# A change to a kernel

A Trainium2 kernel in raw Bass. Each change is traced through the code before it is run; then its result is given, and at the end why.

## The inputs

From the reference program:

~~~python
kernel_name = 'mk_vit_tower_d4_tok_img768_r4_85742b'
~~~

The reference program's inputs, by name, type and shape:

~~~text
x: float32 [64, 64, 64, 3]
L0_tok_W: float32 [768, 192]
L0_tok_b: float32 [192]
L0_tok_pos_emb: float32 [16, 192]
L0_attn_delay_weights: int32 [1, 192]
L0_attn_membrane_potentials: float32 [1, 192]
L0_attn_decay_constant: float32 []
L0_attn_Wq: float32 [192, 192]
L0_attn_Wk: float32 [192, 192]
L0_attn_Wv: float32 [192, 192]
L0_attn_Wo: float32 [192, 192]
L0_attn_bo: float32 [192]
L0_ffn_router_w: float32 [8, 192]
L0_ffn_router_b: float32 [8]
L0_ffn_expert_w: float32 [8, 192, 192]
L0_ffn_expert_b: float32 [8, 192]
L1_attn_Wqkv: float32 [576, 192]
L1_attn_Wproj: float32 [192, 192]
L1_attn_bproj: float32 [192]
L1_attn_s_q: float32 []
L1_attn_s_k: float32 []
L1_attn_s_v: float32 []
L1_attn_s_attn: float32 []
L1_attn_s_after: float32 []
L1_ffn_attn_q: float32 [4, 192, 768]
L1_ffn_attn_k: float32 [4, 192, 768]
L1_ffn_attn_v: float32 [4, 192, 768]
L1_ffn_attn_o: float32 [4, 768, 192]
L1_ffn_ffn_wi: float32 [4, 192, 768]
L1_ffn_ffn_wo: float32 [4, 768, 192]
L1_ffn_ln1: float32 [4, 192]
L1_ffn_ln2: float32 [4, 192]
L1_ffn_ln_f: float32 [192]
L1_ffn_rel_emb: float32 [32, 12]
L1_ffn_gate_w: float32 [2, 192, 8]
L1_ffn_moe_w1: float32 [2, 8, 192, 768]
L1_ffn_moe_w2: float32 [2, 8, 768, 192]
L2_attn_Wq: float32 [192, 192]
L2_attn_bq: float32 [192]
L2_attn_Wk: float32 [192, 192]
L2_attn_bk: float32 [192]
L2_attn_Wv: float32 [192, 192]
L2_attn_bv: float32 [192]
L2_attn_Wo: float32 [192, 192]
L2_attn_bo: float32 [192]
L2_ffn_Wr: float32 [16, 192]
L2_ffn_W1: float32 [16, 192, 768]
L2_ffn_b1: float32 [16, 768]
L2_ffn_W2: float32 [16, 768, 192]
L2_ffn_b2: float32 [16, 192]
L3_attn_wq: float32 [192, 192]
L3_attn_bq: float32 [192]
L3_attn_wk: float32 [192, 192]
L3_attn_bk: float32 [192]
L3_attn_wv: float32 [192, 192]
L3_attn_bv: float32 [192]
L3_attn_wo: float32 [192, 192]
L3_attn_bo: float32 [192]
L3_ffn_router_w: float32 [16, 192]
L3_ffn_w1: float32 [192, 3072]
L3_ffn_w2: float32 [3072, 192]
~~~

## The kernel

This version passes the check below. Parts that the changes do not touch are left out, as marked.

~~~python
from contextlib import ExitStack
import concourse.bass as bass
from concourse import mybir
import numpy as np
ALU = mybir.AluOpType
ACT = mybir.ActivationFunctionType
F32 = mybir.dt.float32
BF16 = mybir.dt.bfloat16
I32 = mybir.dt.int32
U32 = mybir.dt.uint32
AX_X = mybir.AxisListType.X
P = 128
BATCH, SEQ, DIM = 64, 16, 192
TOK = BATCH * SEQ
NT = TOK // P
CH = 96
HALF = 512
REST = DIM - P
SPLIT = 768 + 384
PATCH_CHUNKS = 8
FF = 768
FC = FF // P
# ... lines 23 to 25 left out
ROUND = 1.5 * 2.0 ** 23
S_RING, PT_RING, O_RING, P_RING = 3, 2, 3, 3
QUAD = 32
QUADS = P // QUAD
X_SLOTS, W_SLOTS, O_SLOTS = 3, 4, 3
ROW = DIM + REST + 2
C_TOKEN, C_SECOND = DIM + REST, DIM + REST + 1
# ... lines 33 to 45 left out
def allocate(nc, ctx):
    k = Kern()
    k.nc = nc
    def sb(name, shape, dt=F32):
        return ctx.enter_context(nc.sbuf_tensor(name, shape, dt))
    def sem(name):
        return ctx.enter_context(nc.semaphore(name))
    k.bank = [ctx.enter_context(nc.psum_tensor(f"bank{i}", [P, HALF], F32)) for i in range(8)]
    k.h = sb("h", [P, NT, DIM])
    k.z = sb("z", [P, NT, DIM])
    k.rows = sb("rows", [P, NT, ROW])
    k.xn = k.rows[:, :, 0:DIM]
    k.blank = sb("blank", [P, ROW])
    k.xTs = sb("xT", [P, 2, TOK])
# ... lines 60 to 73 left out
    k.before = [sb(f"before{n}", [P, n_e, n_e]) for n, n_e in enumerate((8, 16, 16))]
# ... lines 75 to 83 left out
    k.wrs = sb("wr", [P, 2, 16])
# ... lines 85 to 91 left out
    k.iota = sb("iota", [P, NB_MAX])
    k.sel = sb("sel", [P, 2, NT, 16])
    k.selb = sb("selb", [P, NT * 16], BF16)
    k.base = sb("base", [P, NT, 16])
    k.picked = sb("picked", [P, 2, NT, 16])
    k.plan = sb("plan", [P, 4, 16])
    k.place = sb("place", [P, 2, NT])
    k.place_i = sb("place_i", [P, 2, NT], U32)
# ... lines 100 to 107 left out
    k.w1s = [sb("w1_0", [P, 2 * FF])]
# ... lines 109 to 146 left out
def issue_loads(sp, k, loads, earlier=0):
# ... lines 148 to 153 left out
    def link(ins, n=1):
        count[0] += 1
        ins.then_inc(sem, 1)
        eng.wait_ge(sem, count[0])
# ... lines 158 to 287 left out
def attention_phase(k, units, width, dim, units_per_bank, heads_in, score, masks, value, ctx_out, prep=None,
                    loads=()):
# ... lines 290 to 375 left out
def out_projection_phase(k, tiles, chunks, rows, ctx, w, dst, bias, loads=()):
    nc = k.nc
    per_bank = min(chunks, 3)
    nb = chunks // per_bank
# ... lines 380 to 430 left out
    sa, pr, ptb = k.sa, k.pr, k.ptb
# ... lines 432 to 543 left out
def narrow_heads_attention(k, qT, kx, vx, near, ctxT, wo, dst, rest, loads=()):
# ... lines 545 to 566 left out
    compact_attention_phase(k, score, near.unsqueeze(1).broadcast_to([P, HEADS, QUAD]), value, ctx_copies, project,
                            dst, rest, loads, spread=False)
def rope_projection_phase(k, w, biases, rope, qT, kT, kx, vx, loads=()):
# ... lines 570 to 730 left out
def router_phase(k, n_e, top, norm, before, has_bias, want_T, loads=(), sparse=False, split=False, part=None):
# ... lines 732 to 736 left out
    with nc.Block(no_gpsimd_drain=True) as block:
# ... lines 738 to 741 left out
        def _(pe):
# ... lines 743 to 747 left out
            if sparse:
                pe.wait_ge(k.chosen, 1)
# ... lines 750 to 752 left out
                mm.then_inc(k.counted, 1)
# ... lines 754 to 757 left out
                mm.then_inc(k.counted, 1)
# ... lines 759 to 765 left out
        def _(act):
            act.wait_ge(k.std_in, 1)
            act.activation(ex, ex, ACT.Exp).then_inc(k.std_out, 1)
# ... lines 769 to 783 left out
def choose_experts(k, dve, link, n_e, top, norm, before, part, count_bank, rank_bank, sparse=True):
# ... lines 785 to 792 left out
    earlier = before[:].unsqueeze(1).broadcast_to(full)
# ... lines 794 to 800 left out
    if sparse:
        dve.tensor_scalar(k.selb[:, 0:NT * n_e].rearrange("p (t e) -> p t e", e=n_e), cw, float(top), None,
                          ALU.is_lt).then_inc(k.chosen, 1)
# ... lines 804 to 818 left out
    if sparse:
        dve.wait_ge(k.normed, 1)
        for c in range(2):
            link(dve.tensor_tensor(k.picked[:, c, :, 0:n_e], k.sel[:, c, :, 0:n_e], cw, ALU.mult))
            link(dve.tensor_reduce(k.gate[:, c, :], k.picked[:, c, :, 0:n_e], AX_X, ALU.add))
def plan_blocks(k, dve, link, n_e, before, part, count_bank, rank_bank):
    nb = blocks_for(n_e)
    used, first, end = (k.plan[:, i, 0:n_e] for i in range(3))
    dve.wait_ge(k.counted, 1)
    link(dve.tensor_scalar(used, count_bank[:, 0:n_e], 1.0 / P, (P - 1.0) / (2 * P), ALU.mult, ALU.add))
    link(dve.tensor_scalar(used, used, ROUND, None, ALU.add))
    link(dve.tensor_scalar(used, used, -ROUND, None, ALU.add))
# ... lines 831 to 847 stand in the diff
                           k.iota[:, 0:nb].unsqueeze(2).broadcast_to([P, nb, n_e]), ALU.is_le))
    mine, last = k.owner[:, 1:nb + 1], k.owner[:, 0:nb]
    source = k.source_f[:, 0:nb]
    link(dve.tensor_reduce(mine, passed, AX_X, ALU.add))
    link(dve.tensor_scalar(mine, mine, float(n_e - 1), None, ALU.min))
    link(dve.tensor_tensor(k.same[:, 0:nb], mine, last, ALU.is_equal))
# ... lines 854 to 859 stand in the diff
                            bass.IndirectOffsetOnAxis(ap=k.source[:, b:b + 1], axis=0),
                            bounds_check=weights.shape[0] - 1, oob_is_err=False
                            ).then_inc(k.expert_loaded[i % W_SLOTS], 16)
def send_rows(pool, k):
    for c in range(2):
        for t in range(NT):
            pool.indirect_dma_start(k.rows_in, bass.IndirectOffsetOnAxis(ap=k.place_i[:, c, t:t + 1], axis=0),
                                    k.rows[:, t, :], None).then_inc(k.sent, 16)
    pool.wait_ge(k.sent, 16 * 2 * NT)
def expert_blocks_phase(k, n_e, func, dst, weights, use_b1=False, send=False, bias=False, scale=None,
                        started=False, loads=()):
    nc = k.nc
    nb = blocks_for(n_e)
    halves = [slice(o * REST, (o + 1) * REST) for o in range(2)]
# ... lines 874 to 877 left out
    with nc.Block(no_gpsimd_drain=True) as block:
        @block.sync
        def _(sp):
            if send:
                sp.wait_ge(k.owner_known, 1)
            for b in range(X_SLOTS if started else 0, nb):
# ... lines 884 to 887 left out
                if 0 <= b - X_SLOTS < len(loads):
                    sp.dma_start(*loads[b - X_SLOTS]).then_inc(k.loaded, 16)
            sp.wait_ge(k.loaded, 16 * len(loads))
# ... lines 891 to 899 left out
        def _(pool):
# ... lines 901 to 914 left out
            for s in range(W_SLOTS):
                pool.wait_ge(k.expert_loaded[s], 16 * fills(nb - 1 - (nb - 1 - s) % W_SLOTS, W_SLOTS))
# ... lines 917 to 920 left out
        def _(pe):
            def turn(b):
                if fills(b, X_SLOTS) > 0:
                    pe.wait_ge(k.x_loaded[b % X_SLOTS], 16 * fills(b, X_SLOTS))
                if b >= 2:
                    pe.wait_ge(k.rows_copied, b - 1)
                for c in range(2):
                    mm = pe.transpose(k.bank[b % 2][:, c * P:(c + 1) * P],
                                      k.xg[b % X_SLOTS][:, c * P:(c + 1) * P], k.ident[:])
                mm.then_inc(k.rows_turned, 1)
            def first(b):
                w = k.ew[b % W_SLOTS]
                pe.wait_ge(k.rows_copied, b + 1)
                if fills(b, W_SLOTS) > 0:
                    pe.wait_ge(k.expert_loaded[b % W_SLOTS], 16 * fills(b, W_SLOTS))
                if b >= 2:
                    pe.wait_ge(k.hid_step, b - 1)
                for m in range(FC):
                    pe.matmul(hidden(b, m % 2)[:, m // 2 * P:(m // 2 + 1) * P], w[:, m * P:(m + 1) * P],
                              k.xgT[b % 2][:, 0, :], start=(m < 2), stop=False)
                for m in range(FC):
                    half = halves[m % 2]
                    mm = pe.matmul(hidden(b, m % 2)[:, m // 2 * P:(m // 2 + 1) * P],
                                   w[half, FF + m // 2 * P:FF + (m // 2 + 1) * P], k.xgT[b % 2][half, 1, :],
                                   start=False, stop=(m >= FC - 2))
                    if m >= FC - 2:
                        mm.then_inc(k.l1_done, 1)
            def second(b):
                w = k.ew[b % W_SLOTS]
                pe.wait_ge(k.hid_step, b + 1)
# ... lines 951 to 972 left out
        def _(act):
            for b in range(nb):
# ... lines 975 to 977 left out
                if use_b1:
                    for m in range(FC):
                        ins = act.activation(k.hg[b % 2][:, m, :], hidden(b, m % 2)[:, m // 2 * P:(m // 2 + 1) * P], func,
                                             bias=k.ew[b % W_SLOTS][:, EXPERT + m:EXPERT + m + 1])
                else:
                    for o in range(2):
                        ins = act.activation(k.hg[b % 2][:, o:FC:2, :],
# ... lines 985 to 1025 left out
def linear_experts_phase(k, w, n_e, loads=()):
    pairs = n_e // 2
# ... lines 1028 to 1064 left out
def hidden_phase(k, n_e, func, dst, expert, groups=((0, 1, 2, 3, 4, 5),), weighted=True, use_b1=False, loads=()):
# ... lines 1066 to 1068 left out
    units = 2 * slots
    n_g = len(groups)
    per_bank = min(n_g, 2)
    banks = 4 * (n_g // per_bank)
# ... lines 1073 to 1075 left out
    def first(pe, r, u):
        s, n = u // 2, u % 2
        if n == 0:
            pe.wait_ge(k.w_loaded[s], 16 + 16 * n_loads * r)
        for m in range(FC):
            g = (r * units + u) * FC + m
            pe.wait_ge(k.hid_step, g + 1)
            for c in range(2):
                mm = pe.matmul(k.bank[(u * FC + m) % 4][:], k.w1[s][:, c, m * P:(m + 1) * P],
                               k.xT[:, c, n * HALF:(n + 1) * HALF], start=(c == 0), stop=(c == 1))
            mm.then_inc(k.l1_done, 1)
    def second(pe, r, u):
# ... lines 1088 to 1100 left out
    with nc.Block(no_gpsimd_drain=True) as block:
# ... lines 1102 to 1129 left out
        def _(act):
            act.sem_inc(k.hid_step, 4)
            def body(r):
                for u in range(units):
                    act.wait_ge(k.acc_step, (r * units + u + 1) * unit_steps)
                    for m in range(FC):
# ... lines 1136 to 1139 left out
                        else:
                            ins = act.activation(k.hT[u % 2][:, m, :], src, func)
# ... lines 1142 to 1148 left out
        def _(dve):
            dve.sem_inc(k.acc_step, start)
            def body(r):
                for u in range(units):
                    for t in range(4):
                        tile = 4 * (u % 2) + t
                        for b in range(n_g // per_bank):
                            i = t * (n_g // per_bank) + b
                            dve.wait_ge(k.l2_done, (r * units + u) * banks + i + 1)
                            for j in range(per_bank):
# ... lines 1159 to 1162 left out
                                if weighted:
                                    col = (slots * r + u // 2) * n_g + b * per_bank + j
                                    ins = dve.scalar_tensor_tensor(out, src, k.cw[:, tile, bass.ds(col, 1)], out,
                                                                   ALU.mult, ALU.add)
                                else:
                                    ins = dve.tensor_tensor(out, src, out, ALU.add)
# ... lines 1169 to 1175 left out
def quant_projection_phase(k, w, qi, ki, qx, vx, loads=()):
    jobs = [(which, m, n) for which in range(2) for m in range(2) for n in range(2)]
    total = len(jobs) + NT // 2
    def place(i):
# ... lines 1180 to 1183 left out
    with k.nc.Block(no_gpsimd_drain=True) as block:
# ... lines 1185 to 1206 left out
        def _(dve):
            link = chain(dve, k.dve_step)
            link(dve.reciprocal(k.rscal[:], k.scal[:, 0:6]))
            for i in range(total):
                bank, rows, cols, col, _ = place(i)
# ... lines 1212 to 1221 left out
        def _(pool):
            pool.memset(vx[:], 0.0).then_inc(k.cleared, 1)
            pool.wait_ge(k.cleared, 1)
            for i in range(total):
                _, rows, cols, _, dst = place(i)
                pool.wait_ge(k.quant_a, i + 1)
                if dst is not None:
                    ins = pool.tensor_scalar(dst, k.tmp[i % 2][0:rows, 1, 0:cols], -ROUND, None, ALU.add)
                else:
                    for j in range(2):
# ... lines 1232 to 1234 left out
                        ins = pool.tensor_scalar(out, src, -ROUND, None, ALU.add)
# ... lines 1236 to 1245 left out
def quant_attention_phase(k, ki, qx, vx, near, wo, dst, rest):
# ... lines 1247 to 1259 left out
    with nc.Block(no_gpsimd_drain=True) as block:
# ... lines 1261 to 1297 left out
        def _(act):
            act.wait_ge(k.half_sum, 1)
            for t in range(NT):
# ... lines 1301 to 1309 left out
                for j in range(2):
                    ins = act.activation(attb[t % 2][quadrant(j), :, quadrant(j)], k.xr[t % 2][quadrant(j)], ACT.Identity,
# ... lines 1312 to 1314 left out
        def _(dve):
# ... lines 1316 to 1324 left out
            for s in range(NT + 2):
                t = s
                if t < NT:
                    x = k.xr[t % 2]
                    dve.wait_ge(k.exp_done, t + 1)
# ... lines 1330 to 1340 left out
                    if t >= 2:
                        dve.wait_ge(k.pv_done, t - 1)
                    for j in range(2, QUADS):
                        ins = dve.tensor_scalar(attb[t % 2][quadrant(j), :, quadrant(j)], x[quadrant(j)], -ROUND, None,
                                                ALU.add)
                    ins.then_inc(k.spread, 1)
                t = s - 1
                if 0 <= t < NT:
                    o = k.octx[t % 2]
                    dve.wait_ge(k.pv_done, t + 1)
                    if t >= 2:
                        dve.wait_ge(k.ctx_copied, t - 1)
# ... lines 1353 to 1355 left out
                if t >= 0:
                    dve.wait_ge(k.projected, t + 1)
                    dve.wait_ge(k.residual, t + 1)
                    dve.tensor_tensor(dst[:, t, :], p_bank(t), dst[:, t, :], ALU.add).then_inc(k.added, 1)
        @block.gpsimd
        def _(pool):
# ... lines 1362 to 1364 left out
            for t in range(NT):
# ... lines 1366 to 1370 left out
                if t >= 2:
                    pool.wait_ge(k.projected, t - 1)
                pool.tensor_scalar(k.ctxT[t % 2][:].rearrange("p c q -> p (c q)"), o[:], -ROUND,
                                   k.scal[:, C_SAFTER:C_SAFTER + 1], ALU.add, ALU.mult).then_inc(k.ctx_copied, 1)
    end_phase(k)
def t5_bias_phase(k, bias16):
    with k.nc.Block(no_gpsimd_drain=True) as block:
        @block.vector
        def _(dve):
            for half in range(2):
                cols = slice(half * SEQ, (half + 1) * SEQ)
# ... lines 1382 to 1384 left out
def t5_pair_phase(k, a_layer, b_layer, buf, z, loads):
    nc = k.nc
    units = 2 * NT
    pairs = [(k.bank[2 * i], k.bank[2 * i + 1]) for i in range(3)]
    score_bank, turn_bank = k.bank[6], k.bank[7]
    halves = [slice(o * REST, (o + 1) * REST) for o in range(2)]
    eps = 1e-6
    def layer(u):
        return (a_layer, b_layer)[u // NT]
    def tile(u):
        return z[:, u % NT, :]
    def turned_second(u):
        return buf.xb[u % 2][:] if u < NT else k.xTs[:, :, (u - NT) * P:(u - NT + 1) * P]
# ... lines 1398 to 1401 left out
    with nc.Block(no_gpsimd_drain=True) as block:
# ... lines 1403 to 1406 left out
        def _(pe):
            def features(pair, w, x):
                for m in range(FC):
                    pe.matmul(pair[m % 2][:, even(m)], w[:, m * P:(m + 1) * P], x[:, 0, :], start=(m < 2), stop=False)
                for m in range(FC):
                    half = halves[m % 2]
                    mm = pe.matmul(pair[m % 2][:, even(m)], w[half, FF + m // 2 * P:FF + (m // 2 + 1) * P],
                                   x[half, 1, :], start=False, stop=(m >= FC - 2))
                return mm
            def turn(u):
# ... lines 1417 to 1438 stand in the diff
                    for o in range(2):
# ... lines 1440 to 1445 stand in the diff
                    if w >= 1:
                        pe.wait_ge(k.ffn_out, w)
                    for m in range(FC):
                        for j in range(QUADS):
                            rows = slice(j * QUAD, (j + 1) * QUAD)
                            mm = pe.matmul(score_bank[rows, m * 2 * QUAD:(m + 1) * 2 * QUAD], buf.qT[u % 2][:, m, rows],
                                           buf.kx[u % 2][:, m, :, rows], start=True, stop=True)
                    mm.then_inc(k.scores, 1)
                if 0 <= w < NT:
                    pe.wait_ge(k.second_kept, w + 1)
                    features(pairs[0], layer(w).wi, buf.xb[w % 2]).then_inc(k.l1_done, 1)
                if 0 <= a < units:
                    pe.wait_ge(k.spread, a + 1)
                    pe.wait_ge(k.v_kept_a, min(s + 1, units))
                    pe.wait_ge(k.v_kept_v, min(s + 1, units))
                    banks = pairs[1] + pairs[2]
                    for m in range(FC):
                        for o in range(2):
                            for j in range(QUADS):
                                rows = slice(j * QUAD, (j + 1) * QUAD)
                                mm = pe.matmul(banks[j][64 * o:64 * o + 64, m * QUAD:(m + 1) * QUAD],
# ... lines 1467 to 1479 stand in the diff
                    else:
                        pe.wait_ge(k.ffn_out, w)
                    if w < NT:
                        pe.wait_ge(k.relu_a, w + 1)
                        pe.wait_ge(k.relu_v, w + 1)
                        for m in range(FC):
                            mm = pe.matmul(score_bank[:, 0:DIM], buf.hT[w % 2][:, m, :], layer(w).wo2[:, m, :],
# ... lines 1487 to 1505 stand in the diff
                return act.activation(buf.junk[:, which, u % 2, :], tile(u), ACT.Square, accum_out=buf.ssq[:, which, u:u + 1])
            def keep_turned(dst, weights):
                for c in range(2):
                    ins = act.activation(dst[:, c, :], turn_bank[:, c * P:(c + 1) * P], ACT.Copy, scale=weights[:, c:c + 1])
                return ins
            for u in range(2):
# ... lines 1512 to 1517 stand in the diff
                    act.wait_ge(k.q_made, u + 1)
                    if u >= 2:
                        act.wait_ge(k.scores, u - 1)
# ... lines 1521 to 1582 stand in the diff
                    dve.wait_ge(k.projected, w + 1)
                    dve.tensor_tensor(tile(w), turn_bank[:, 0:DIM], tile(w), ALU.add).then_inc(k.added, 1)
                    norm(w, 1, k.scaled_second, k.normed_second)
                if u < units:
                    dve.wait_ge(k.k_made, u + 1)
                    if u >= 2:
                        dve.wait_ge(k.scores, u - 1)
                    else:
                        dve.wait_ge(k.cleared, 2 * u + 2)
# ... lines 1592 to 1599 stand in the diff
                        dve.wait_ge(k.pv_done, u - 1)
                    dve.tensor_copy(buf.v[u % 2][:, FF // 2:FF], pairs[2][1][:, 0:FF // 2]).then_inc(k.v_kept_v, 1)
                    dve.wait_ge(k.scores, u + 1)
                    if u >= 2:
                        dve.wait_ge(k.exp_done, u - 1)
                    sa = buf.sa[u % 2]
                    dve.tensor_tensor(sa[:], score_bank[:, 0:HEADS * QUAD].rearrange("p (h q) -> p h q", q=QUAD),
                                      k.t5_bias[:], ALU.add).then_inc(k.biased, 1)
                    dve.wait_ge(k.biased, u + 1)
                    dve.tensor_reduce(buf.nmax[:, u % 2, :], sa[:], AX_X, ALU.max).then_inc(k.max_done, 1)
                if 0 <= w < NT:
                    dve.wait_ge(k.l1_done, w + 1)
                    if w >= 2:
                        dve.wait_ge(k.l2_done, w - 1)
                    dve.tensor_scalar(buf.hT[w % 2][:, 1:FC:2, :], three(pairs[0][1]), 0.0, None,
                                      ALU.max).then_inc(k.relu_v, 1)
                if u < units:
                    pr = buf.pr[u % 2]
                    dve.wait_ge(k.exp_done, u + 1)
                    dve.tensor_reduce(buf.rsum[:, u % 2, :], pr[:], AX_X, ALU.add).then_inc(k.summed, 1)
# ... lines 1620 to 1622 left out
                    if u >= 2:
                        dve.wait_ge(k.pv_done, u - 1)
                    dve.transpose(buf.ptb[u % 2][:], pr[:]).then_inc(k.spread, 1)
                if w >= 0:
                    dve.wait_ge(k.l2_done, w + 1)
                    if w < NT:
                        ins = dve.tensor_tensor(tile(w), score_bank[:, 0:DIM], tile(w), ALU.add)
                    else:
                        ins = dve.tensor_copy(k.logits[:, w - NT, 0:8], score_bank[:, 0:8])
                    ins.then_inc(k.ffn_out, 1)
        @block.gpsimd
        def _(pool):
            per_head = [P, HEADS, QUAD]
            link = chain(pool, k.pool_step)
            def double(u, which, squared, scaled, doubled):
                root = buf.rstd[:, which, u:u + 1]
                pool.wait_ge(squared, u + 1)
                link(pool.tensor_scalar(root, buf.ssq[:, which, u:u + 1], 1.0 / DIM, eps, ALU.mult, ALU.add))
                pool.tensor_tensor(root, root, buf.power[:], ALU.pow).then_inc(scaled, 1)
                pool.wait_ge(scaled, u + 1)
# ... lines 1643 to 1650 stand in the diff
                    pool.wait_ge(k.cleared, 2 * i + o + 1)
            for s in range(units + 2):
# ... lines 1653 to 1660 stand in the diff
                    pool.tensor_tensor(sa[:], sa[:], buf.nmax[:, u % 2, :].unsqueeze(2).broadcast_to(per_head),
                                       ALU.subtract).then_inc(k.shifted, 1)
                    pool.wait_ge(k.inverted, u + 1)
                    pool.tensor_tensor(pr[:], pr[:], buf.rinv[:, u % 2, :].unsqueeze(2).broadcast_to(per_head),
                                       ALU.mult).then_inc(k.normalised, 1)
    end_phase(k)
def t5_choice_phase(k, part, weights, loads):
    nc = k.nc
    n_e, nb = 8, blocks_for(8)
    halves = [slice(o * REST, (o + 1) * REST) for o in range(2)]
    with nc.Block(no_gpsimd_drain=True) as block:
        @block.sync
        def _(sp):
            for dst, src in loads:
                sp.dma_start(dst, src).then_inc(k.loaded, 16)
# ... lines 1676 to 1680 left out
                sp.wait_ge(k.x_loaded[i], 16)
            sp.wait_ge(k.loaded, 16 * len(loads))
# ... lines 1683 to 1711 stand in the diff
                    i = 4 * n + t
                    if i >= 4:
                        pe.wait_ge(k.acc_step, i - 3)
                    for m in range(FC):
# ... lines 1716 to 1722 stand in the diff
                               start=(t == 0), stop=(t == NT - 1))
            mm.then_inc(k.counted, 1)
            width = NT * n_e
            for s in range(NT):
# ... lines 1727 to 1734 stand in the diff
        def _(act):
            act.wait_ge(k.std_in, 1)
            act.activation(k.ex[:, :, 0:n_e], k.ex[:, :, 0:n_e], ACT.Exp).then_inc(k.std_out, 1)
            for n in range(2):
                for m in range(FC):
                    i = n * FC + m
                    act.wait_ge(k.l1_done, i + 1)
                    act.activation(k.hT[n][:, m, :], k.bank[i % 4][:], ACT.Relu).then_inc(k.hid_step, 1)
# ... lines 1743 to 1750 left out
def build(nc, a, out, stop=99):
    with ExitStack() as ctx:
# ... lines 1753 to 1760 left out
        def tensor(stack, name, shape, dt=F32):
            return stack.enter_context(nc.sbuf_tensor(name, shape, dt))
# ... lines 1763 to 1775 left out
        def expert_slots(w1, w2, b1, base=0):
# ... lines 1777 to 1836 left out
        with stage() as st:
# ... lines 1838 to 1841 left out
            wo = tensor(st, "l1_wo", [P, 2, DIM])
# ... lines 1843 to 1854 left out
            quant_attention_phase(k, ki, qx, vx, near01[:], wo, k.h, k.bias)
        if stop <= 3:
            return store(k, out)
        with stage() as st:
            k.t5_bias = tensor(st, "t5_bias", [P, HEADS, QUAD])
            bias16 = tensor(st, "bias16", [P, HEADS, SEQ])
            one, two = Kern(), Kern()
            one.qkv = k.wA[:, 0:3 * SPLIT].rearrange("p (w n) -> p w n", w=3)
            two.qkv = tensor(st, "t5_qkv", [P, 3, SPLIT])
            one.wi, two.wi = tensor(st, "t5_wi", [P, SPLIT]), k.w1s[0][:, 0:SPLIT]
            one.wo2, two.wo2 = tensor(st, "t5_wo2", [P, FC, DIM]), k.w2[0]
            one.wo, two.wo = (tensor(st, f"t5_wo{i}", [P, FC, DIM]) for i in range(2))
# ... lines 1867 to 1878 stand in the diff
            with nc.Fori(0, 2) as r:
                with stage() as sub:
# ... lines 1881 to 1883 left out
                    buf.xa, buf.xb = ring("xa", [P, 2, P]), ring("xb", [P, 2, P])
                    buf.qT, buf.kx, buf.v = ring("qT", [P, FC, P]), ring("kx", [P, FC, 2, P]), ring("v", [P, FF])
                    buf.sa, buf.pr, buf.ptb = (ring(name, [P, HEADS, QUAD]) for name in ("sa", "pr", "ptb"))
                    buf.ctx, buf.hT = ring("ctx", [P, FC, P]), ring("hT", [P, FC, P])
                    buf.power = tensor(sub, "t5_power", [P, 1])
                    buf.junk = tensor(sub, "t5_junk", [P, 2, 2, DIM])
                    buf.ssq, buf.rstd = (tensor(sub, f"t5_{name}", [P, 2, 2 * NT]) for name in ("ssq", "rstd"))
# ... lines 1891 to 1897 stand in the diff
                    k.hT = [tensor(sub, f"t5_hidden{i}", [P, FC, HALF]) for i in range(2)]
                    k.rank_a = tensor(sub, "t5_ra", [P, NT * 64])
# ... lines 1900 to 1907 left out
        for level in (2, 3):
            with stage() as st:
# ... lines 1910 to 1913 left out
                wo = tensor(st, f"l{level}_wo", [CH, 2, DIM])
# ... lines 1915 to 1986 left out
    return np.repeat(v, P, axis=0)
def columns(v):
    return np.asarray(v).reshape(2, CH).T
def lay_out(i):
# ... lines 1991 to 2025 left out
    for n_e in (8, 16):
        nb = blocks_for(n_e)
# ... lines 2028 to 2046 left out
    q = np.arange(SEQ)
    rel = q[None, :] - q[:, None]
    dist = np.abs(rel)
# ... lines 2050 to 2056 stand in the diff
    a["t5_wi"] = np.stack([split_columns(i["L1_ffn_ffn_wi"][l], P) for l in layers])
    a["t5_wo2"] = np.stack([hidden_major(i["L1_ffn_ffn_wo"][l]) for l in layers])
    a["t5_ln1"] = np.stack([twice(i["L1_ffn_ln1"][l]) for l in layers])
    a["t5_ln2s"] = np.stack([twice(i["L1_ffn_ln2"][l]) for l in layers])
    a["t5_lnf"] = rows(i["L1_ffn_ln_f"])
    a["t5_gate"] = np.stack([split_rows(i["L1_ffn_gate_w"][m]) for m in range(2)])
    a["t5_moe"] = np.concatenate([np.concatenate([split_columns(w1, P), hidden_major(w2).reshape(P, -1)], axis=1)
                                  for w1, w2 in zip(i["L1_ffn_moe_w1"].reshape(16, DIM, FF),
                                                    i["L1_ffn_moe_w2"].reshape(16, FF, DIM))])
# ... lines 2066 to 2078 left out
    cols = []
# ... lines 2080 to 2098 left out
~~~

## The check

Each version is built for the chip and then run in the instruction-level simulator with its race detector on. The run must end, and the outputs must be finite and agree with the reference within bounds. A version can fail by a data race, a semaphore race, a deadlock, NaN or inf, wrong values, a read of memory that it has not written, or a refusal by the build. The simulator fills memory that was never written with NaN and refuses most reads of bytes that still belong to an earlier tile.

## Change 1, to the kernel above

~~~diff
--- before.py
+++ after.py
@@ -831,17 +831,6 @@
     square = k.rank_a[:, 0:n_e * n_e].rearrange("p (e f) -> p e f", f=n_e)
     link(dve.tensor_tensor(square, used.unsqueeze(1).broadcast_to([P, n_e, n_e]), before[:], ALU.mult))
     link(dve.tensor_reduce(first, square, AX_X, ALU.add))
-    dve.wait_ge(k.counted, 2)
-    base = k.base[:, :, 0:n_e]
-    link(dve.scalar_tensor_tensor(base, first.unsqueeze(1).broadcast_to([P, NT, n_e]), float(P),
-                                  rank_bank[:, 0:NT * n_e].rearrange("p (t e) -> p t e", e=n_e), ALU.mult, ALU.add))
-    for c in range(2):
-        link(dve.tensor_tensor(k.picked[:, c, :, 0:n_e], k.sel[:, c, :, 0:n_e], base, ALU.mult))
-        link(dve.tensor_reduce(k.place[:, c, :], k.picked[:, c, :, 0:n_e], AX_X, ALU.add))
-    link(dve.tensor_tensor(k.picked[:, 0, :, 0:n_e], k.sel[:, 1, :, 0:n_e],
-                           k.iota[:, 0:n_e].unsqueeze(1).broadcast_to([P, NT, n_e]), ALU.mult))
-    link(dve.tensor_reduce(k.rows[:, :, C_SECOND], k.picked[:, 0, :, 0:n_e], AX_X, ALU.add))
-    dve.tensor_copy(k.place_i[:], k.place[:]).then_inc(k.chosen, 1)
     link(dve.tensor_tensor(end, first, used, ALU.add))
     passed = k.rank_b[:, 0:nb * n_e].rearrange("p (b e) -> p b e", e=n_e)
     link(dve.tensor_tensor(passed, end.unsqueeze(1).broadcast_to([P, nb, n_e]),
@@ -854,6 +843,17 @@
     link(dve.tensor_scalar(source, mine, float(P), part, ALU.mult, ALU.add))
     link(dve.tensor_tensor(k.same[:, 0:nb], k.same[:, 0:nb], k.cont[0 if n_e == 8 else 1][:], ALU.mult))
     dve.tensor_tensor(k.source[:, 0:nb], source, k.same[:, 0:nb], ALU.add).then_inc(k.chosen, 1)
+    dve.wait_ge(k.counted, 2)
+    base = k.base[:, :, 0:n_e]
+    link(dve.scalar_tensor_tensor(base, first.unsqueeze(1).broadcast_to([P, NT, n_e]), float(P),
+                                  rank_bank[:, 0:NT * n_e].rearrange("p (t e) -> p t e", e=n_e), ALU.mult, ALU.add))
+    for c in range(2):
+        link(dve.tensor_tensor(k.picked[:, c, :, 0:n_e], k.sel[:, c, :, 0:n_e], base, ALU.mult))
+        link(dve.tensor_reduce(k.place[:, c, :], k.picked[:, c, :, 0:n_e], AX_X, ALU.add))
+    link(dve.tensor_tensor(k.picked[:, 0, :, 0:n_e], k.sel[:, 1, :, 0:n_e],
+                           k.iota[:, 0:n_e].unsqueeze(1).broadcast_to([P, NT, n_e]), ALU.mult))
+    link(dve.tensor_reduce(k.rows[:, :, C_SECOND], k.picked[:, 0, :, 0:n_e], AX_X, ALU.add))
+    dve.tensor_copy(k.place_i[:], k.place[:]).then_inc(k.chosen, 1)
 def fetch_expert(pool, k, i, nb, weights):
     b = sorted_block(i, nb)
     pool.indirect_dma_start(k.ew[i % W_SLOTS][:, 0:weights.shape[1]], None, weights,
@@ -1417,22 +1417,31 @@
                 pe.transpose(turn_bank[:, 0:P], k.rows[:, u % NT, 0:P], k.ident[:])
                 return pe.transpose(turn_bank[:, P:2 * P], k.rows[:, u % NT, P:C_TOKEN], k.ident[:])
             for s in range(-1, units + 2):
-                u, a, w = s, s - 1, s - 2
+                u, a, w, n = s, s - 1, s - 2, s + 1
                 if 0 <= u < units:
                     qkv, x = layer(u).qkv, buf.xa[u % 2]
+                    if u == NT:
+                        pe.wait_ge(k.loaded, 16 * len(loads))
                     pe.wait_ge(k.first_kept, u + 1)
-                    if w >= 1 and w - 1 < NT:
-                        pe.wait_ge(k.relu_a, w)
-                        pe.wait_ge(k.relu_v, w)
                     features(pairs[0], qkv[:, 0, :], x).then_inc(k.q_made, 1)
-                    if u >= 2:
-                        pe.wait_ge(k.ctx_copied, u - 1)
+                if 0 <= w < units:
+                    pe.wait_ge(k.ctx_copied, w + 1)
+                    for m in range(FC):
+                        mm = pe.matmul(turn_bank[:, 0:DIM], buf.ctx[w % 2][:, m, :], layer(w).wo[:, m, :],
+                                       start=(m == 0), stop=(m == FC - 1))
+                    mm.then_inc(k.projected, 1)
+                if 0 <= u < units:
                     features(pairs[1], qkv[:, 1, :], x).then_inc(k.k_made, 1)
-                if 0 <= w < units:
-                    pe.wait_ge(k.normed_second, w + 1)
-                    pe.wait_ge(k.doubled_second, w + 1)
-                    turn(w).then_inc(k.turned_second, 1)
+                if n < units:
+                    pe.wait_ge(k.normed_first, n + 1)
+                    pe.wait_ge(k.doubled_first, n + 1)
+                    if w >= 0:
+                        pe.wait_ge(k.added, w + 1)
+                    turn(n).then_inc(k.turned_first, 1)
                 if 0 <= u < units:
+                    if u == 1:
+                        pe.wait_ge(k.v_kept_a, 1)
+                        pe.wait_ge(k.v_kept_v, 1)
                     for o in range(2):
                         pe.matmul(pairs[2][o][:, 0:FF // 2], x[:, 0, :], qkv[:, 2, o * FF // 2:(o + 1) * FF // 2],
                                   start=True, stop=False)
@@ -1440,6 +1449,13 @@
                         mm = pe.matmul(pairs[2][o][:, 0:FF // 2], x[halves[o], 1, :], qkv[halves[o], 2, FF:SPLIT],
                                        start=False, stop=True)
                     mm.then_inc(k.v_made, 1)
+                if 0 <= w < units:
+                    pe.wait_ge(k.normed_second, w + 1)
+                    pe.wait_ge(k.doubled_second, w + 1)
+                    if n < units:
+                        pe.wait_ge(k.first_kept, n + 1)
+                    turn(w).then_inc(k.turned_second, 1)
+                if 0 <= u < units:
                     pe.wait_ge(k.q_kept, u + 1)
                     pe.wait_ge(k.k_kept_a, u + 1)
                     pe.wait_ge(k.k_kept_v, u + 1)
@@ -1467,13 +1483,6 @@
                                                buf.v[a % 2][rows, (2 * m + o) * 64:(2 * m + o + 1) * 64],
                                                buf.ptb[a % 2][rows, 2 * m + o, :], start=True, stop=True)
                     mm.then_inc(k.pv_done, 1)
-                n = s + 1
-                if n < units:
-                    pe.wait_ge(k.normed_first, n + 1)
-                    pe.wait_ge(k.doubled_first, n + 1)
-                    if w >= 0:
-                        pe.wait_ge(k.second_kept, w + 1)
-                    turn(n).then_inc(k.turned_first, 1)
                 if 0 <= w < units:
                     if u < units:
                         pe.wait_ge(k.biased, u + 1)
@@ -1487,19 +1496,10 @@
                                            start=(m == 0), stop=(m == FC - 1))
                     else:
                         pe.wait_ge(k.second_kept, w + 1)
-                        if w == NT:
-                            pe.wait_ge(k.loaded, 16 * len(loads))
-                        x = turned_second(w)
-                        pe.matmul(score_bank[:, 0:8], x[:, 0, :], k.wrs[:, 0, 0:8], start=True, stop=False)
-                        mm = pe.matmul(score_bank[:, 0:8], x[0:REST, 1, :], k.wrs[0:REST, 1, 0:8], start=False, stop=True)
+                        x2 = turned_second(w)
+                        pe.matmul(score_bank[:, 0:8], x2[:, 0, :], k.wrs[:, 0, 0:8], start=True, stop=False)
+                        mm = pe.matmul(score_bank[:, 0:8], x2[0:REST, 1, :], k.wrs[0:REST, 1, 0:8], start=False, stop=True)
                     mm.then_inc(k.l2_done, 1)
-                if 0 <= a < units:
-                    pe.wait_ge(k.ctx_copied, a + 1)
-                    pe.wait_ge(k.first_kept, min(s + 2, units))
-                    for m in range(FC):
-                        mm = pe.matmul(turn_bank[:, 0:DIM], buf.ctx[a % 2][:, m, :], layer(a).wo[:, m, :],
-                                       start=(m == 0), stop=(m == FC - 1))
-                    mm.then_inc(k.projected, 1)
         @block.scalar
         def _(act):
             def square(u, which):
@@ -1512,6 +1512,15 @@
                 square(u, 0).then_inc(k.squared_first, 1)
             act.wait_ge(k.turned_first, 1)
             keep_turned(buf.xa[0], layer(0).ln1).then_inc(k.first_kept, 1)
+            def keep_context(a):
+                act.wait_ge(k.pv_done, a + 1)
+                if a >= 2:
+                    act.wait_ge(k.projected, a - 1)
+                banks = pairs[1] + pairs[2]
+                for j in range(QUADS):
+                    ins = act.activation(buf.ctx[a % 2][:, :, j * QUAD:(j + 1) * QUAD],
+                                         banks[j][:, 0:FC * QUAD].rearrange("p (m q) -> p m q", q=QUAD), ACT.Copy)
+                ins.then_inc(k.ctx_copied, 1)
             for s in range(units + 2):
                 u, a, w, n = s, s - 1, s - 2, s + 1
                 if u < units:
@@ -1521,62 +1530,59 @@
                     for o in range(2):
                         ins = act.activation(buf.qT[u % 2][:, o:FC:2, :], three(pairs[0][o]), ACT.Copy)
                     ins.then_inc(k.q_kept, 1)
+                if 0 <= w < units:
+                    act.wait_ge(k.added, w + 1)
+                    square(w, 1).then_inc(k.squared_second, 1)
+                if u < units:
                     act.wait_ge(k.k_made, u + 1)
                     if u < 2:
                         act.wait_ge(k.cleared, 2 * u + 2)
                     for o in range(2):
                         ins = act.activation(buf.kx[u % 2][halves[o], 0:FC:2, o, :], three(pairs[1][0])[halves[o]], ACT.Copy)
                     ins.then_inc(k.k_kept_a, 1)
-                if 0 <= w < units:
-                    act.wait_ge(k.turned_second, w + 1)
-                    if 2 <= w < NT:
-                        act.wait_ge(k.l1_done, w - 1)
-                    if w == NT:
+                if n < units:
+                    act.wait_ge(k.turned_first, n + 1)
+                    if n >= 2:
+                        act.wait_ge(k.v_made, n - 1)
+                    if n == NT:
                         act.wait_ge(k.loaded, 16 * len(loads))
-                    keep_turned(turned_second(w), layer(w).ln2).then_inc(k.second_kept, 1)
+                    keep_turned(buf.xa[n % 2], layer(n).ln1).then_inc(k.first_kept, 1)
+                if n + 1 < units:
+                    if n + 1 >= NT:
+                        act.wait_ge(k.ffn_out, n + 2 - NT)
+                    square(n + 1, 0).then_inc(k.squared_first, 1)
                 if u < units:
                     act.wait_ge(k.v_made, u + 1)
                     if u >= 2:
                         act.wait_ge(k.pv_done, u - 1)
                     act.activation(buf.v[u % 2][:, 0:FF // 2], pairs[2][0][:, 0:FF // 2], ACT.Copy).then_inc(k.v_kept_a, 1)
+                if 0 <= w < units:
+                    act.wait_ge(k.turned_second, w + 1)
+                    if 2 <= w < NT:
+                        act.wait_ge(k.l1_done, w - 1)
+                    keep_turned(turned_second(w), layer(w).ln2).then_inc(k.second_kept, 1)
+                if w >= NT and a < units:
+                    keep_context(a)
+                if u < units:
+                    act.wait_ge(k.shifted, u + 1)
+                    if u >= 2:
+                        act.wait_ge(k.spread, u - 1)
+                    act.activation(buf.pr[u % 2][:], buf.sa[u % 2][:], ACT.Exp).then_inc(k.exp_done, 1)
                 if 0 <= w < NT:
                     act.wait_ge(k.l1_done, w + 1)
                     if w >= 2:
                         act.wait_ge(k.l2_done, w - 1)
                     act.activation(buf.hT[w % 2][:, 0:FC:2, :], three(pairs[0][0]), ACT.Relu).then_inc(k.relu_a, 1)
-                if u < units:
-                    act.wait_ge(k.shifted, u + 1)
-                    if u >= 2:
-                        act.wait_ge(k.spread, u - 1)
-                    act.activation(buf.pr[u % 2][:], buf.sa[u % 2][:], ACT.Exp).then_inc(k.exp_done, 1)
-                if 0 <= a < units:
-                    act.wait_ge(k.pv_done, a + 1)
-                    if a >= 2:
-                        act.wait_ge(k.projected, a - 1)
-                    banks = pairs[1] + pairs[2]
-                    for j in range(QUADS):
-                        ins = act.activation(buf.ctx[a % 2][:, :, j * QUAD:(j + 1) * QUAD],
-                                             banks[j][:, 0:FC * QUAD].rearrange("p (m q) -> p m q", q=QUAD), ACT.Copy)
-                    ins.then_inc(k.ctx_copied, 1)
-                if n < units:
-                    act.wait_ge(k.turned_first, n + 1)
-                    if n >= 2:
-                        act.wait_ge(k.v_made, n - 1)
-                    keep_turned(buf.xa[n % 2], layer(n).ln1).then_inc(k.first_kept, 1)
-                if n + 1 < units:
-                    if n + 1 >= NT:
-                        act.wait_ge(k.ffn_out, n + 2 - NT)
-                    square(n + 1, 0).then_inc(k.squared_first, 1)
-                if 0 <= a < units:
-                    act.wait_ge(k.added, a + 1)
-                    square(a, 1).then_inc(k.squared_second, 1)
+                if w < NT and a >= 0:
+                    keep_context(a)
         @block.vector
         def _(dve):
             def norm(u, which, scaled, normed):
                 dve.wait_ge(scaled, u + 1)
                 dve.tensor_scalar(k.xn[:, u % NT, :], tile(u), buf.rstd[:, which, u:u + 1], None,
                                   ALU.mult).then_inc(normed, 1)
-            norm(0, 0, k.scaled_first, k.normed_first)
+            for u in range(2):
+                norm(u, 0, k.scaled_first, k.normed_first)
             for s in range(units + 2):
                 u, w = s, s - 2
                 if w >= 0:
@@ -1592,8 +1598,8 @@
                     for o in range(2):
                         ins = dve.tensor_copy(buf.kx[u % 2][halves[o], 1:FC:2, o, :], three(pairs[1][1])[halves[o]])
                     ins.then_inc(k.k_kept_v, 1)
-                if s + 1 < units:
-                    norm(s + 1, 0, k.scaled_first, k.normed_first)
+                if s + 2 < units:
+                    norm(s + 2, 0, k.scaled_first, k.normed_first)
                 if u < units:
                     dve.wait_ge(k.v_made, u + 1)
                     if u >= 2:
@@ -1643,8 +1649,9 @@
                 pool.tensor_scalar(k.rows[:, u % NT, DIM:C_TOKEN], z[:, u % NT, P:DIM], root, None,
                                    ALU.mult).then_inc(doubled, 1)
             link(pool.memset(buf.power[:], -0.5))
-            double(0, 0, k.squared_first, k.scaled_first, k.doubled_first)
-            pool.wait_ge(k.doubled_first, 1)
+            for u in range(2):
+                double(u, 0, k.squared_first, k.scaled_first, k.doubled_first)
+            pool.wait_ge(k.doubled_first, 2)
             for i in range(2):
                 for o in range(2):
                     pool.memset(buf.kx[i][halves[1 - o], :, o, :], 0.0).then_inc(k.cleared, 1)
@@ -1653,8 +1660,8 @@
                 u, w = s, s - 2
                 if w >= 0:
                     double(w, 1, k.squared_second, k.scaled_second, k.doubled_second)
-                if s + 1 < units:
-                    double(s + 1, 0, k.squared_first, k.scaled_first, k.doubled_first)
+                if s + 2 < units:
+                    double(s + 2, 0, k.squared_first, k.scaled_first, k.doubled_first)
                 if u < units:
                     sa, pr = buf.sa[u % 2], buf.pr[u % 2]
                     pool.wait_ge(k.max_done, u + 1)
@@ -1683,29 +1690,28 @@
         @block.gpsimd
         def _(pool):
             pool.wait_ge(k.chosen, 2)
+            for i in range(W_SLOTS):
+                fetch_expert(pool, k, i, nb, weights)
+            pool.wait_ge(k.chosen, 3)
             send_rows(pool, k)
             pool.sem_inc(k.owner_known, 1)
-            pool.wait_ge(k.chosen, 3)
-            for i in range(W_SLOTS):
-                fetch_expert(pool, k, i, nb, weights)
             for i in range(W_SLOTS):
                 pool.wait_ge(k.expert_loaded[i], 16)
             pool.dma_reset(k.sem_range)
         @block.tensor
         def _(pe):
-            def first(n):
+            def first(n, m):
                 cols = slice(n * HALF, (n + 1) * HALF)
-                for m in range(0, FC, 2):
-                    i = n * FC + m
-                    if i >= 4:
-                        pe.wait_ge(k.hid_step, i - 2)
-                    banks = [k.bank[(i + o) % 4][:] for o in range(2)]
-                    for o in range(2):
-                        pe.matmul(banks[o], k.w1s[0][:, (m + o) * P:(m + o + 1) * P], k.xTs[:, 0, cols],
-                                  start=True, stop=False)
-                    for o in range(2):
-                        pe.matmul(banks[o], k.w1s[0][halves[o], FF + m // 2 * P:FF + (m // 2 + 1) * P],
-                                  k.xTs[halves[o], 1, cols], start=False, stop=True).then_inc(k.l1_done, 1)
+                i = n * FC + m
+                if i >= 4:
+                    pe.wait_ge(k.hid_step, i - 2)
+                banks = [k.bank[(i + o) % 4][:] for o in range(2)]
+                for o in range(2):
+                    pe.matmul(banks[o], k.w1s[0][:, (m + o) * P:(m + o + 1) * P], k.xTs[:, 0, cols],
+                              start=True, stop=False)
+                for o in range(2):
+                    pe.matmul(banks[o], k.w1s[0][halves[o], FF + m // 2 * P:FF + (m // 2 + 1) * P],
+                              k.xTs[halves[o], 1, cols], start=False, stop=True).then_inc(k.l1_done, 1)
             def second(n):
                 pe.wait_ge(k.hid_step, (n + 1) * FC)
                 for t in range(4):
@@ -1716,7 +1722,7 @@
                         mm = pe.matmul(k.bank[4 + t][:, 0:DIM], k.hT[n][:, m, t * P:(t + 1) * P], k.w2[0][:, m, :],
                                        start=(m == 0), stop=(m == FC - 1))
                     mm.then_inc(k.l2_done, 1)
-            first(0)
+            first(0, 0)
             pe.wait_ge(k.chosen, 1)
             for t in range(NT):
                 mm = pe.matmul(k.bank[4][:, 0:n_e], k.onesb[:], k.selb[:, t * n_e:(t + 1) * n_e],
@@ -1727,8 +1733,9 @@
                 mm = pe.matmul(k.bank[5][:, s * n_e:width], (k.onesb if s else k.tri)[:],
                                k.selb[:, 0:width - s * n_e], start=(s == 0), stop=(s == NT - 1))
             mm.then_inc(k.counted, 1)
-            first(1)
-            pe.wait_ge(k.chosen, 2)
+            for i in range(2, 2 * FC, 2):
+                first(i // FC, i % FC)
+            pe.wait_ge(k.chosen, 3)
             second(0)
             second(1)
         @block.scalar
@@ -1867,12 +1874,9 @@
             one.ln1, two.ln1 = (tensor(st, f"t5_ln1{i}", [P, 2]) for i in range(2))
             one.ln2, two.ln2 = tensor(st, "t5_ln2", [P, 2]), k.ln2s
             def pair_loads(first):
-                second = first + 1
                 return ([(one.qkv[:, i, :], a["t5_wqkv"][first, :, i, :]) for i in range(3)]
-                        + [(one.wo[:], a["t5_wo"][first]), (one.wi[:], a["t5_wi"][first]), (one.wo2[:], a["t5_wo2"][first])]
-                        + [(two.qkv[:, i, :], a["t5_wqkv"][second, :, i, :]) for i in range(3)]
-                        + [(two.wo[:], a["t5_wo"][second]), (one.ln1[:], a["t5_ln1"][first]),
-                           (two.ln1[:], a["t5_ln1"][second]), (one.ln2[:], a["t5_ln2s"][first])])
+                        + [(one.wo[:], a["t5_wo"][first]), (one.wi[:], a["t5_wi"][first]), (one.wo2[:], a["t5_wo2"][first]),
+                           (one.ln1[:], a["t5_ln1"][first]), (one.ln2[:], a["t5_ln2s"][first])])
             norm_phase(k, k.h, 1e-5, loads=pair_loads(0) + [(bias16[:], a["t5_bias16"]), (k.bias[:], a["t5_lnf"])])
             t5_bias_phase(k, bias16)
             t5_start_phase(k)
@@ -1891,7 +1895,8 @@
                     buf.nmax, buf.rsum, buf.rinv = (tensor(sub, f"t5_{name}", [P, 2, HEADS])
                                                     for name in ("nmax", "rsum", "rinv"))
                     t5_pair_phase(k, one, two, buf, k.z,
-                                  loads=[(two.wi, a["t5_wi"][2 * r + 1]), (two.wo2[:], a["t5_wo2"][2 * r + 1]),
+                                  loads=[(two.qkv[:], a["t5_wqkv"][2 * r + 1]), (two.wo[:], a["t5_wo"][2 * r + 1]),
+                                         (two.ln1[:], a["t5_ln1"][2 * r + 1]), (two.wi, a["t5_wi"][2 * r + 1]), (two.wo2[:], a["t5_wo2"][2 * r + 1]),
                                          (two.ln2[:], a["t5_ln2s"][2 * r + 1]), (k.wrs[:, :, 0:8], a["t5_gate"][r]),
                                          clear_rows(blocks_for(8))])
                 with stage() as sub:
@@ -2050,7 +2055,7 @@
     large = 8 + (np.log(np.maximum(dist, 1).astype(np.float32) / 8) / np.log(16) * 8).astype(np.int32)
     bucket = (rel > 0) * 16 + np.where(dist < 8, dist, np.minimum(large, 15))
     a["t5_bias16"] = np.concatenate([i["L1_ffn_rel_emb"][bucket].transpose(0, 2, 1)] * (P // SEQ), axis=0)
-    layers = (0, 1, 2, 3, 3, 3)
+    layers = (0, 1, 2, 3, 3)
     a["t5_wqkv"] = np.stack([np.stack([split_columns(i[f"L1_ffn_attn_{c}"][l], by) for c, by in (("q", P), ("k", P), ("v", FF // 2))],
                                         axis=1) for l in layers])
     a["t5_wo"] = np.stack([hidden_major(i["L1_ffn_attn_o"][l]) for l in layers])
~~~

### Trace

1. The diff, hunk by hunk.
   - `plan_blocks`: the block computing `base`/`place`/`place_i` moves behind `k.source`, so `k.chosen` value 2 now means source and 3 means place. Buffers: plan, picked, rows C_SECOND, bank 5.
   - t5 PE: the projection moves to the next step's start, after Q. turn(n) follows K. turn(w) follows V. Touches turn_bank, pairs[0..2] and waits.
   - t5 ACT: new order, with `keep_context` placed by `w` against NT.
   - t5 DVE and Pool: the first norm runs two units ahead.
   - `t5_choice_phase`: Pool fetches before sending; `first(n, m)` is split; PE waits chosen 3.
   - Loads: `two.qkv`, `two.wo`, `two.ln1` move into the pair phase; `layers` has 5 entries.

2. `plan_blocks`. Does the moved block still find its operands? `first` is plan row 1. The lines now ahead write `end` (row 2), rank_b, owner, same, source_f and source; none writes row 1, `k.sel` or `k.picked`. `end`, `first` and the block's own chain are linked. The unlinked source write is not read by the moved block. Both `chosen` increments come from DVE with linked waits between them, so 2 and 3 arrive in order.

3. `t5_choice_phase`, Pool. `chosen` 2 precedes `fetch_expert`, which reads `k.source`: written by the instruction that carries the increment. `chosen` 3 precedes `send_rows`, which reads `place_i` and C_SECOND; C_SECOND was linked before `place_i`. `owner_known` still follows the send. Other users of `plan_blocks` may lie in the unseen part of `router_phase`; the printed `expert_blocks_phase(send=...)` waits for `owner_known` in a later block, which suggests that place is consumed after the phase end.

4. `t5_choice_phase`, PE. `first(0,0)` does i=0 and 1; then i=2,4,...,10 gives `first(0,2)`, `(0,4)`, `(1,0)`, `(1,2)`, `(1,4)`. All 12 chunks appear. At i=4 the wait is hid_step 2, freeing banks 0 and 1; at i=10 it is 8, freeing chunks 6 and 7 in banks 2 and 3. Can `first(0,4)` hang? ACT runs Exp before its Relus, and the counts are now issued earlier, so no. `second` writes banks 4 to 7, and banks 4 and 5 hold the counts and ranks read by DVE. Bank 5 is now read after `chosen` 2, so a wait of 2 would race; the line is `pe.wait_ge(k.chosen, 3)`. Closed.

5. turn_bank in the pair phase. PE at step s does: Q(u), proj(w), K(u), turn(n), V(u), turn(w), scores(u), l1(w), pv(a), l2(w).
   - proj(w) over turn(w-1): the previous step waited `second_kept` w, in l1 for w-1<8 or in the gate branch for later ones. At s=2 the last content is turn(2); Q(2) has waited `first_kept` 3.
   - turn(n) over proj(w): `pe.wait_ge(k.added, w + 1)`. At s=0 and 1 the older turn was kept, by `first_kept` u+1.
   - turn(w) over turn(n): `first_kept` n+1. At s=15, n=16 does not exist, and `normed_second` w+1 lies behind `added` on DVE.
   So no reader meets a writer.

6. pairs[0]. The removed relu waits guarded Q(u) over l1(w-1). At the previous step, l2(w-1) waited `relu_a` and `relu_v` of that count: with s=10, l2(7) waited 8. l1(w) over Q(u) follows `q_kept`. Closed.

7. pairs[1] and pairs[2]. At s=2, K(2) and V(2) overwrite pv(0). The removed wait was ctx_copied u-1 = 1; the projection waits w+1 = 1 before K. At s=1 no pv has run: K(1) over K(0) was covered by the `k_kept` waits at s=0, and V(1) over V(0) needs the added `v_kept` 1 pair, since step 0 has no pv to wait there. Closed. pv(a) over K and V waits for both kept values.

8. score_bank. scores(u) at s≥3 waits `ffn_out` w. At s=1 it follows `k_kept_v` 2, which DVE issues after its linked `biased` of unit 0. l2(w) waits `biased` u+1. Closed.

9. k.rows. norm(s+2) writes slot (s+2)%8; its last reader is turn second of unit s-6, at PE step s-4. For s=6: unit 8, slot 0, unit 0. ACT's square waits `ffn_out` 1, behind l2(0), behind turn second(0), then Pool, then DVE by `scaled_first`. The same chain orders z tile 0's new value. norm(w,1) and `double(w,1)` overwrite the first-norm rows of w only after projection w, long after turn first(w).

10. ACT buffers. `xa[n % 2]` waits v_made n-1, the V of unit n-2, its last reader. xb waits l1_done w-1 for unit w-2. ctx slot a%2 waits projected a-1, which is proj(a-2), issued at step s-1. `keep_context` covers a=0..8 at s=1..9 (w<8) and a=9..15 at s=10..16: none missed, none doubled. At s=17, w=15 and a=16 skips.

11. Is there a cycle? Start: turn(0) needs normed and doubled 1. At s=0, turn(1) needs normed_first 2, from DVE's two-unit prologue. ACT keeps turn(1), squares unit 2; Pool doubles 2; DVE norms 2, then waits for V(0), which PE issues without needing norm 2.
   Middle, s=5: proj(3), DVE adds 3, ACT after Q copy squares it, Pool scales, DVE norms 3; PE K(5), turn(6) with norm 6 made at s=4; ACT keeps it and squares 7; V(5), turn second(3), kept; scores; l1(3); pv(4) with spread from s=4; Exp needs only DVE and Pool. Relu, context, l2(3).
   Late, s=10: `keep_context(9)` before Exp(10) needs pv_done 10, which needs spread 10 from step 9 and v_kept 11; ACT's V copy is earlier and DVE's copy waits only pv_done 9. No cycle. s=17: proj(15), turn second(15), gate.

12. Loads. `two.ln1` is first read by ACT at n==8, after the `loaded` wait; `two.qkv` by PE at u==8, after its own wait. `two.wo`, `two.ln2` and `k.wrs` are read later on those engines, so the removed w==NT waits are covered. `two.qkv[:]` is [P, 3, SPLIT], matching `a["t5_wqkv"][2*r+1]`. Layer indices reach 3 here. If `pair_loads` is called for the next pair, its `first` reaches 4, within five entries; that call is left out. The SP body is left out; the total 16*len(loads) follows the list.

13. Names. `x` and `qkv` stay set between the split `if 0 <= u < units` blocks; the gate input was renamed `x2`, and `n` is set at the loop head. Semaphores such as normed_first and doubled_first have one incrementing engine, and Pool's prologue wait of 2 matches its two doubles.

14. Weighing. No fault follows from the printed lines. The riskiest new access is proj(w) and turn(n) sharing turn_bank inside one step; `pe.wait_ge(k.added, w + 1)` and `first_kept` n+1 close it. The remaining doubt lies in the left-out SP body and `router_phase`. The forecast is a pass.

Verdict before the run: it passes the check (chance of passing: 86 in 100).

### Result

The version passed the check.

## Why change 1 passed

A near version failed with a data race:

~~~text
PsumBankConflict: PSUM bank conflict (core 0): PE WRITE(bank4) and the earlier Activation READ(bank4) both use PSUM bank 4, partitions 0-31, and nothing orders them: the earlier instruction is Activation instruction #109 and engine PE is only synchronized with Activation instructions through #108.
Prior Instruction I-4730 : ACT Activation wait:S[v_made]>=1 out=[dt.float32@t5_v0_set:[[768, 128], [1, 384]]] in=[dt.float32@bank4_set:[[512, 128], [1, 384]], 0, 1, 0] func=ActivationFunctionType.Copy  update:S[v_kept_a]++1
[cut]
~~~

From that version to this one:

~~~diff
--- before.py
+++ after.py
@@ -1440,4 +1440,7 @@
                     turn(n).then_inc(k.turned_first, 1)
                 if 0 <= u < units:
+                    if u == 1:
+                        pe.wait_ge(k.v_kept_a, 1)
+                        pe.wait_ge(k.v_kept_v, 1)
                     for o in range(2):
                         pe.matmul(pairs[2][o][:, 0:FF // 2], x[:, 0, :], qkv[:, 2, o * FF // 2:(o + 1) * FF // 2],
~~~

The easiest place to break was V of unit 1, which overwrites `pairs[2]` at step 1. The rule, from the message: a PE write and an earlier Activation read of one PSUM bank and partitions must be ordered. The Trainium skill likewise calls for semaphore-guarding PSUM by bank × quadrant.

In the kernel before the change, Activation issued its V copy, then Exp, before `keep_turned(...)` of unit 1. PE's `pe.wait_ge(k.first_kept, u + 1)` at u = 1 therefore covered the V copy of unit 0. Exp, through `shifted` and `max_done`, covered the Vector copy too.

Now `keep_turned` and the next square precede the V copy, so those waits no longer reach it. From u = 2 on, pv of the previous step has waited `k.v_kept_a` and `k.v_kept_v`. Step 0 has no pv, so only u = 1 lacks an order; the lines under `if u == 1:` supply it.

The near version lacks exactly those lines. Its message names the Activation copy waiting `v_made` ≥ 1, reading bank 4 and updating `v_kept_a`, as #109, with PE synchronised only through #108. Instruction #108 is likely the square of unit 2, reached through `doubled_first` before turn(2).

The trace in hindsight. The forecast was right. Step 7 decided it: V(1) over V(0) is covered by the added `v_kept` pair, "since step 0 has no pv to wait there", which is what the near version's failure shows. Step 14 ranked the shared turn_bank as riskiest, though that run points to `pairs[2]` at u = 1.

Step 11 has false words: "DVE's copy waits only pv_done 9". At u = 10 it also waits `k.v_made` 11; since PE issues V(10) before pv(9), no cycle follows.

Steps 3 and 12 rested on left-out lines: the rest of `router_phase`, the SP body and any `pair_loads` call after the printed `pair_loads(0)`. The pass settles these doubts for the simulated run; behaviour on a chip is not run.

To carry over. When an engine's instructions are reordered, check which buffer reads a wait used to cover through that engine's program order, especially in first trips where the steady-state wait (here pv's) does not yet exist.
